# A change to a kernel

A Trainium2 kernel in raw Bass. Each change is traced through the code before it is run; then its result is given, and at the end why.

## The inputs

The reference program's inputs, by name, type and shape:

~~~text
x: float32 [6250, 256]
src: int32 [200000]
dst: int32 [200000]
L0_gnn_Wk: float32 [256, 256]
L0_gnn_bk: float32 [256]
L0_gnn_Wq: float32 [256, 256]
L0_gnn_bq: float32 [256]
L0_gnn_Wv: float32 [256, 256]
L0_gnn_bv: float32 [256]
L0_gnn_Wa: float32 [256, 256]
L0_gnn_ba: float32 [256]
L0_gnn_rel_att: float32 [8, 32, 32]
L0_gnn_rel_msg: float32 [8, 32, 32]
L0_gnn_rel_pri: float32 [8]
L0_gnn_skip: float32 []
L0_mix_kln_weight: float32 [8, 1, 32]
L0_mix_kln_bias: float32 [8, 1, 32]
L0_mix_vln_weight: float32 [8, 1, 32]
L0_mix_vln_bias: float32 [8, 1, 32]
L0_ffn_Wg: float32 [256, 8]
L0_ffn_bg: float32 [8]
L0_ffn_W1: float32 [8, 256, 1024]
L0_ffn_b1: float32 [8, 1024]
L0_ffn_W2: float32 [8, 1024, 256]
L0_ffn_b2: float32 [8, 256]
~~~

## The kernel

This version passes the check below. Parts that the changes do not touch are left out, as marked.

~~~python
from contextlib import ExitStack
import concourse.bass as bass
from concourse import mybir
F32 = mybir.dt.float32
I32 = mybir.dt.int32
U32 = mybir.dt.uint32
ALU = mybir.AluOpType
ACT = mybir.ActivationFunctionType
X = mybir.AxisListType.X
P = 128
N = 6250
E = 200000
D = 256
H = 8
DK = D // H
HALVES = D // P
NT = 50
RT = -(-N // P)
NP = NT * P
SLOTS = 8
GROUPS = 8
FAST = SLOTS * GROUPS
UNROLL = 3
BLOCKS = 13
EROWS = BLOCKS * P
SCHED = 512
SKIP = 65536.0
PASSES = -(-RT * GROUPS // UNROLL)
NEG = -1.0e30
LN_EPS = 1e-5
NE = 8
HID = 1024
HC = HID // P
TOK = 2 * P
PJ = 9
ATT = 30
SPL = 12
FFN = 12
def bcast(ap, dims):
    return ap.to_broadcast(dims)
def build(nc, a, out):
    kvd = nc.dram_tensor("kv_table", (NP, 2 * D), F32, kind="Internal").ap()
    xntd = nc.dram_tensor("xn_transposed", (NT, P, D), F32, kind="Internal").ap()
    aggd = nc.dram_tensor("aggregated", (NT, P, D), F32, kind="Internal").ap()
    rpd = nc.dram_tensor("row_pointers", ((NT + 1) * P, 1), I32, kind="Internal").ap()
    schedd = nc.dram_tensor("schedule", (SCHED, 1), I32, kind="Internal").ap()
    with ExitStack() as root:
        root.enter_context(nc.allow_non_contiguous_dma(reason="columns of a few thousand entries, once"))
        def sb(ctx, name, shape, dt=F32):
            return ctx.enter_context(nc.sbuf_tensor(name, shape, dt))
        def pb(ctx, name, shape, dt=F32):
            return ctx.enter_context(nc.psum_tensor(name, shape, dt))
        def sem(name):
            return root.enter_context(nc.semaphore(name))
        ident = sb(root, "ident", [P, P])
        ones = sb(root, "ones", [P, P])
        a_fold = sb(root, "a_fold", [P, HALVES, D])
        mix_w = sb(root, "mix_w", [P, HALVES, P])
        aba = sb(root, "aba", [P, D])
# ... lines 60 to 77 left out
        bias = sb(pro, "bias", [P, 3 * D])
# ... lines 79 to 175 left out
        w1 = sb(root, "w1", [P, NE, HALVES, HID])
        w2 = sb(root, "w2", [P, NE, HC, D])
        wg = sb(root, "wg", [P, HALVES, NE])
        b1 = sb(root, "b1", [P, NE * HC])
        b1r = sb(root, "b1r", [NE * HC, P])
        b2 = sb(root, "b2", [NE, D])
        bgb = sb(root, "bgb", [P, NE])
        iotae = sb(root, "iotae", [P, NE])
        fx = sb(root, "fx", [P, 2, D])
        fxnt = sb(root, "fxnt", [P, 2, HALVES, P])
        fagg = sb(root, "fagg", [P, 2, D])
        faggt = sb(root, "faggt", [P, 2, HALVES, P])
        x2 = sb(root, "x2", [P, 2, D])
        x3 = sb(root, "x3", [P, 2, D])
        x3t = sb(root, "x3t", [P, HALVES, TOK])
        fst = sb(root, "fst", [P, 2, 6])
        fmv = sb(root, "fmv", [P, 2, 2])
        frs = sb(root, "frs", [P, 2, 1])
        lg = sb(root, "lg", [P, 2, NE])
        top = sb(root, "top", [P, 2, 8])
        topi = sb(root, "topi", [P, 2, 8], U32)
        topf = sb(root, "topf", [P, 2, 8])
        gw = sb(root, "gw", [P, 2, 4])
        wd = sb(root, "wd", [P, 2, NE])
        wd2 = sb(root, "wd2", [P, 2, NE])
        wdt = sb(root, "wdt", [NE, 2, P])
        hid = sb(root, "hid", [P, 2, HC, TOK])
        ffn_ps = ExitStack()
        ps_h = pb(ffn_ps, "ps_h", [P, 4, 2, TOK])
        ps_y = pb(ffn_ps, "ps_y", [P, 2, 2, D])
        ps_a = pb(ffn_ps, "ps_a", [P, 2, D])
        ps_b = pb(ffn_ps, "ps_b", [P, 512])
        names = """pool_const w_in small_in first_in dve_pre dve_prj dve_att dve_pjl dve_attl dve_spt dve_spl dve_ffl ffn_step dve_step act_pre pe_pre
# ... lines 209 to 213 left out
            w_ffn w_ffns fx_in fagg_in fxn_in agt_ps agt_sb res_ps var2 std2 x3_ready x3_ps x3_sb gate_ps gate_d gate_e gate_n wd_ready wdt_ps wdt_sb
            b2_ps h_ps h_sb y_ps y_used out_ready outd in_free b1_ps ffn_const""".split()
        S = {n: sem(n) for n in names}
# ... lines 217 to 220 left out
        def chain(eng, s, i=0, per=0, first=0):
            n = [0]
            def link(ins, carry=False):
                n[0] += 1
                ins.then_inc(s, 1)
                eng.wait_ge(s, i * per + first + n[0])
                if carry:
                    eng.sem_inc(S["dve_step"], 1)
            link.n = n
            return link
# ... lines 231 to 233 left out
        def gather(pool, dst_ap, table, idx_ap, bound, s):
            pool.indirect_dma_start(out=dst_ap, out_offset=None, in_=table,
                                    in_offset=bass.IndirectOffsetOnAxis(ap=idx_ap, axis=0),
                                    bounds_check=bound, oob_is_err=False).then_inc(s, 16)
        def pool_wait(pool, s, value):
            pool.wait_ge(s, value)
            pool.sem_inc(S["pool_step"], 1)
        @block.sync
        def _(sp):
# ... lines 243 to 279 left out
            sp.sem_inc(S["agg_ready"], 1)
            sp.dma_start(wg[:, :, :], a["L0_ffn_Wg"].rearrange("(c p) n -> p c n", p=P)).then_inc(S["w_ffns"], 16)
            sp.dma_start(b1r[:, :], a["L0_ffn_b1"].rearrange("e (c p) -> (e c) p", p=P)).then_inc(S["w_ffns"], 16)
            sp.dma_start(b2[:, :], a["L0_ffn_b2"]).then_inc(S["w_ffns"], 16)
            sp.dma_start(bgb[:, :], a["L0_ffn_bg"].partition_broadcast(P)).then_inc(S["w_ffns"], 16)
            for e in range(NE):
                sp.dma_start(w1[:, e], a["L0_ffn_W1"][e].rearrange("(c p) n -> p c n", p=P)).then_inc(S["w_ffn"], 16)
                sp.dma_start(w2[:, e], a["L0_ffn_W2"][e].rearrange("(c p) n -> p c n", p=P)).then_inc(S["w_ffn"], 16)
            sp.sem_inc(S["x2_free"], 1)
            def load(i):
                sp.dma_start(fagg[:, :, :], aggd[bass.ds(2 * i, 2)].rearrange("t p f -> p t f")).then_inc(S["fx_in"], 16)
                sp.dma_start(fxnt[:, :, :, :], xntd[bass.ds(2 * i, 2)].rearrange("t p (c f) -> p t c f", c=HALVES))\
                    .then_inc(S["fx_in"], 16)
                sp.dma_start(fx[:, :, :], a["x"][bass.ds(2 * i * P, TOK), :].rearrange("(t p) f -> p t f", p=P))\
                    .then_inc(S["fx_in"], 16)
            def store(i):
                sp.wait_ge(S["out_ready"], i + 1)
                sp.dma_start(out[bass.ds(2 * i * P, TOK), :].rearrange("(t p) f -> p t f", p=P), x2[:, :, :])\
                    .then_inc(S["outd"], 16)
                sp.wait_ge(S["outd"], 16 * i + 16)
                sp.sem_inc(S["x2_free"], 1)
            load(0)
            with sp.Fori(0, NT // 2 - 1) as i:
                sp.wait_ge(S["in_free"], i + 1)
                load(i + 1)
                store(i)
            store(NT // 2 - 1)
            sp.wait_ge(S["outd"], 16 * (NT // 2))
        @block.gpsimd
        def _(pool):
            g = nc.gpsimd
            g.memset(ident[:, :], 0.0).then_inc(S["pool_const"], 1)
            g.memset(ones[:, :], 1.0).then_inc(S["pool_const"], 1)
            g.memset(rel[:, :, :, :], 0.0).then_inc(S["pool_const"], 1)
# ... lines 314 to 375 left out
            g.iota(topi[:, 0, :], [[1, NE]], base=0, channel_multiplier=0).then_inc(S["ffn_const"], 1)
        @block.tensor
        def _(pe):
# ... lines 379 to 409 left out
            nc.tensor.transpose(ps_small[0:NT, 0:P], deg_f[:, :], ident[:, :]).then_inc(S["pe_pre"], 1)
# ... lines 411 to 467 left out
            pe.wait_ge(S["agg_ready"], 1)
            pe.wait_ge(S["w_ffns"], 64)
            nc.tensor.transpose(ps_b[:, 0:NE * HC], b1r[:, :], ident[0:NE * HC, 0:NE * HC]).then_inc(S["b1_ps"], 1)
            pe.wait_ge(S["w_ffn"], 16 * 2 * NE)
            pe.wait_ge(S["ffn_const"], 2)
            with pe.Fori(0, NT // 2) as i:
                pe.wait_ge(S["fx_in"], 48 * i + 48)
                pe.wait_ge(S["ffn_step"], i + 1)
                for b in range(2):
                    for c in range(HALVES):
                        ins = nc.tensor.transpose(ps_a[:, b, c * P:(c + 1) * P], fagg[:, b, c * P:(c + 1) * P], ident[:, :])
                ins.then_inc(S["agt_ps"], 1)
                pe.wait_ge(S["agt_sb"], i + 1)
                for b in range(2):
                    for c in range(HALVES):
                        mm(ps_a[:, b, :], faggt[:, b, c, :], a_fold[:, c, :], start=(c == 0), stop=False, skip_group_check=True)
                    for c in range(HALVES):
                        ins = mm(ps_a[:, b, c * P:(c + 1) * P], fxnt[:, b, c, :], mix_w[:, c, :], start=False,
                                 stop=(c == 1), skip_group_check=True)
                ins.then_inc(S["res_ps"], 1)
                pe.wait_ge(S["x3_ready"], i + 1)
                for b in range(2):
                    for c in range(HALVES):
                        ins = nc.tensor.transpose(ps_a[:, c, b * P:(b + 1) * P], x3[:, b, c * P:(c + 1) * P], ident[:, :])
                ins.then_inc(S["x3_ps"], 1)
                pe.wait_ge(S["x3_sb"], i + 1)
                for b in range(2):
                    for c in range(HALVES):
                        ins = mm(ps_b[:, 64 + b * NE:64 + (b + 1) * NE], x3t[:, c, b * P:(b + 1) * P], wg[:, c, :],
                                 start=(c == 0), stop=(c == HALVES - 1), skip_group_check=True)
                ins.then_inc(S["gate_ps"], 1)
                def up(e):
                    for q in range(HC // 2):
                        pe.wait_ge(S["h_sb"], 32 * i + 4 * e + q + 1)
                        for j in range(2):
                            c0 = (2 * q + j) * P
                            for c in range(HALVES):
                                ins = mm(ps_h[:, q, j, :], w1[:, e, c, c0:c0 + P], x3t[:, c, :],
                                         start=(c == 0), stop=(c == HALVES - 1), skip_group_check=True)
                        ins.then_inc(S["h_ps"], 1)
                def down(e):
                    pe.wait_ge(S["h_sb"], 32 * i + 4 * (e + 1) + 4)
                    pe.wait_ge(S["y_used"], 8 * i + e + 1)
                    for b in range(2):
                        for c in range(HC):
                            ins = mm(ps_y[:, e % 2, b, :], hid[:, e % 2, c, b * P:(b + 1) * P], w2[:, e, c, :],
                                     start=(c == 0), stop=(c == HC - 1))
                    ins.then_inc(S["y_ps"], 1)
                up(0)
                for e in range(1, NE):
                    up(e)
                    down(e - 1)
                down(NE - 1)
                pe.wait_ge(S["wd_ready"], i + 1)
                for b in range(2):
                    ins = nc.tensor.transpose(ps_b[0:NE, 128 + b * P:128 + (b + 1) * P], wd[:, b, :], ident[:, :])
                ins.then_inc(S["wdt_ps"], 1)
                pe.wait_ge(S["wdt_sb"], i + 1)
                for b in range(2):
                    ins = mm(ps_a[:, b, :], wdt[:, b, :], b2[:, :], start=True, stop=True)
                ins.then_inc(S["b2_ps"], 1)
        @block.scalar
        def _(act):
# ... lines 531 to 573 left out
            act.wait_ge(S["agg_ready"], 1)
            act.wait_ge(S["b1_ps"], 1)
            ac(b1[:, :], ps_b[:, 0:NE * HC], ACT.Copy).then_inc(S["ffn_const"], 1)
            act.wait_ge(S["ffn_const"], 2)
            act.sem_inc(S["h_sb"], 4)
            with act.Fori(0, NT // 2) as i:
                act.wait_ge(S["agt_ps"], i + 1)
                ac(faggt[:, :, :, :], ps_a[:, :, :].rearrange("p b (c f) -> p b c f", c=HALVES), ACT.Copy).then_inc(S["agt_sb"], 1)
                act.wait_ge(S["var2"], i + 1)
                ac(frs[:, :, :], fmv[:, :, 1:2], ACT.Sqrt, bias=eps_ln).then_inc(S["std2"], 1)
                act.wait_ge(S["x3_ps"], i + 1)
                ac(x3t[:, :, :], ps_a[:, :, :], ACT.Copy).then_inc(S["x3_sb"], 1)
                act.wait_ge(S["gate_d"], i + 1)
                ac(gw[:, :, 1:2], gw[:, :, 0:1], ACT.Exp).then_inc(S["gate_e"], 1)
                for e in range(NE):
                    for q in range(HC // 2):
                        act.wait_ge(S["h_ps"], 32 * i + 4 * e + q + 1)
                        if e > 1:
                            act.wait_ge(S["y_ps"], 8 * i + e - 1)
                        for j in range(2):
                            c = 2 * q + j
                            ins = ac(hid[:, e % 2, c, :], ps_h[:, q, j, :], ACT.Gelu, bias=b1[:, e * HC + c:e * HC + c + 1])
                        ins.then_inc(S["h_sb"], 1)
                act.wait_ge(S["wdt_ps"], i + 1)
                ac(wdt[:, :, :], ps_b[0:NE, 128:128 + 2 * P].rearrange("p (b f) -> p b f", b=2), ACT.Copy).then_inc(S["wdt_sb"], 1)
        @block.vector
        def _(dve):
# ... lines 601 to 625 left out
            v.tensor_copy(a_fold[:, :, :], ps_small[:, :].rearrange("p (c n) -> p c n", c=HALVES)).then_inc(S["dve_pre"], 1)
# ... lines 627 to 754 left out
            def column(tab, t, w):
                return tab[:, bass.ds(t, 1), :].rearrange("p a f -> p (a f)")
            def e3(k):
                return ex[k][:, :].rearrange("p (s h) -> p s h", s=SLOTS)
            def heads(ap):
                return ap.rearrange("p (h d) -> p h d", h=H)
# ... lines 761 to 763 left out
            def scores(k):
                return red(ex[k][:, :], prod[:, :].rearrange("p (a d) -> p a d", d=DK), X, ALU.add)
            def mask(k, neg):
                return tt(e3(k), e3(k), bcast(neg.unsqueeze(2), [P, SLOTS, H]), ALU.add)
            def minus_max(k):
                return red(hneg[k][:, :], e3(k).rearrange("p s h -> p h s"), X, ALU.max, negate=True)
            def running(k, t):
                return tt(nmax[k][:, :], hneg[k][:, :], column(m_tab, t, H), ALU.min)
# ... lines 772 to 791 left out
            def tile_of(place):
                return place // GROUPS
# ... lines 794 to 895 left out
            dve.wait_ge(S["ffn_const"], 2)
            dve.wait_ge(S["w_ffns"], 64)
            link(v.tensor_copy(iotae[:, :], topi[:, 0, :]))
            dve.sem_inc(S["y_used"], 2)
            dve.sem_inc(S["ffn_step"], 1)
            with dve.Fori(0, NT // 2) as i:
                ln = chain(dve, S["dve_ffl"], i, FFN)
                dve.wait_ge(S["res_ps"], i + 1)
                dve.wait_ge(S["fx_in"], 48 * i + 48)
                dve.wait_ge(S["x2_free"], i + 1)
                ln(tt(x2[:, :, :], ps_a[:, :, :], fx[:, :, :], ALU.add))
                dve.sem_inc(S["in_free"], 1)
                ln(tt(x2[:, :, :], x2[:, :, :], bcast(aba[:, :].unsqueeze(1), [P, 2, D]), ALU.add))
                for b in pairs:
                    ins = v.bn_stats(fst[:, b, :], x2[:, b, :])
                ln(ins, carry=True)
                v.bn_aggr(fmv[:, 0, :], fst[:, 0, :])
                v.bn_aggr(fmv[:, 1, :], fst[:, 1, :]).then_inc(S["var2"], 1)
                dve.wait_ge(S["std2"], i + 1)
                ln(v.reciprocal(frs[:, :, :], frs[:, :, :]))
                for b in pairs:
                    ins = ts(x3[:, b, :], x2[:, b, :], fmv[:, b, 0:1], frs[:, b, :], ALU.subtract, ALU.mult)
                ins.then_inc(S["x3_ready"], 1)
                dve.wait_ge(S["gate_ps"], i + 1)
                ln(tt(lg[:, :, :], ps_b[:, 64:64 + 2 * NE].rearrange("p (b e) -> p b e", b=2),
                      bcast(bgb[:, :].unsqueeze(1), [P, 2, NE]), ALU.add), carry=True)
                for b in pairs:
                    ins = v.max(top[:, b, :], lg[:, b, :])
                ln(ins, carry=True)
                for b in pairs:
                    v.max_index(topi[:, b, :], top[:, b, :], lg[:, b, :])
                tt(gw[:, :, 0:1], top[:, :, 1:2], top[:, :, 0:1], ALU.subtract).then_inc(S["gate_d"], 1)
                dve.wait_ge(S["gate_d"], i + 1)
                ln(v.tensor_copy(topf[:, :, :], topi[:, :, :]))
                dve.wait_ge(S["gate_e"], i + 1)
                ln(ts(gw[:, :, 2:3], gw[:, :, 1:2], 1.0, None, ALU.add))
                ln(v.reciprocal(gw[:, :, 3:4], gw[:, :, 2:3]))
                ln(tt(gw[:, :, 2:3], gw[:, :, 1:2], gw[:, :, 3:4], ALU.mult))
                for b in pairs:
                    ts(wd[:, b, :], iotae[:, :], topf[:, b, 0:1], gw[:, b, 3:4], ALU.is_equal, ALU.mult)
                    ins = ts(wd2[:, b, :], iotae[:, :], topf[:, b, 1:2], gw[:, b, 2:3], ALU.is_equal, ALU.mult)
                ln(ins)
                tt(wd[:, :, :], wd[:, :, :], wd2[:, :, :], ALU.add).then_inc(S["wd_ready"], 1)
                dve.wait_ge(S["wd_ready"], i + 1)
                for e in range(NE):
                    dve.wait_ge(S["y_ps"], 8 * i + e + 1)
                    for b in pairs:
                        ins = stt(x2[:, b, :], ps_y[:, e % 2, b, :], wd[:, b, e:e + 1], x2[:, b, :], ALU.mult, ALU.add)
                    ins.then_inc(S["y_used"], 1)
                    dve.wait_ge(S["y_used"], 8 * i + e + 3)
                dve.wait_ge(S["b2_ps"], i + 1)
                ln(tt(x2[:, :, :], x2[:, :, :], ps_a[:, :, :], ALU.add))
                dve.sem_inc(S["out_ready"], 1)
                dve.sem_inc(S["ffn_step"], 1)
                assert ln.n[0] == FFN, ln.n[0]
def kernel(**inputs):
    import numpy as np
    import concourse.bacc as bacc
    from concourse.bass_utils import run_bass_kernel_spmd as run
    nc = bacc.Bacc("TRN2", target_bir_lowering=False, num_devices=1)
    arrays = {k: np.ascontiguousarray(v) for k, v in inputs.items()}
    arrays["x"] = np.concatenate([arrays["x"], np.zeros((NP - N, D), arrays["x"].dtype)])
    arrays["src"] = np.concatenate([arrays["src"], np.zeros(FAST, arrays["src"].dtype)]).reshape(-1, 1)
    arrays["dst"] = np.concatenate([arrays["dst"], np.full(EROWS * P - E, 1 << 20, arrays["dst"].dtype)]).reshape(EROWS, P)
    for k in arrays:
        if "ln_" in k:
            arrays[k] = arrays[k].reshape(-1)
    arrays["L0_gnn_skip"] = arrays["L0_gnn_skip"].reshape(1)
    dram = {k: nc.dram_tensor(k, v.shape, mybir.dt.from_np(v.dtype), kind="ExternalInput").ap() for k, v in arrays.items()}
    out = nc.dram_tensor("out", (NP, D), F32, kind="ExternalOutput").ap()
    build(nc, dram, out)
    r = run(nc, [arrays], core_ids=[0])
    return r.results[0]["out"][:N]
~~~

## The check

Each version is built for the chip and then run in the instruction-level simulator with its race detector on. The run must end, and the outputs must be finite and agree with the reference within bounds. A version can fail by a data race, a semaphore race, a deadlock, NaN or inf, wrong values, a read of memory that it has not written, or a refusal by the build. The simulator fills memory that was never written with NaN and refuses most reads of bytes that still belong to an earlier tile. The race detector takes semaphore waits and drains, with what follows from them, as order. Queue order serves between TensorE's matmuls and transposes, except in the row-tile case below; on another engine it does not order a compute instruction's write after an earlier compute instruction's read, whatever the distance. It also counts as data races, when nothing orders them, two engines on one PSUM bank and 32-partition quadrant, reads included; two matmuls from different row tiles of one tiling mode into one bank and quadrant; and two Pool instructions in which different Q7 cores both read or both write the same 16 partitions, the cores being counted from each operand's start partition. A wait on an engine's compute instruction covers its earlier compute instructions. Most reads of SBUF or PSUM bytes last written under another tensor's name are refused, padding included.

## Change 1, to the kernel above

~~~diff
--- before.py
+++ after.py
@@ -32,10 +32,15 @@
 HID = 1024
 HC = HID // P
 TOK = 2 * P
+NB = 5
+CAP = NP
+LEAST = -(-2 * NP // TOK)
+MOST = LEAST + NE
+TABLE = 64
 PJ = 9
 ATT = 30
 SPL = 12
-FFN = 12
+RTL = 18
 def bcast(ap, dims):
     return ap.to_broadcast(dims)
 def build(nc, a, out):
@@ -43,6 +48,9 @@
     xntd = nc.dram_tensor("xn_transposed", (NT, P, D), F32, kind="Internal").ap()
     aggd = nc.dram_tensor("aggregated", (NT, P, D), F32, kind="Internal").ap()
     rpd = nc.dram_tensor("row_pointers", ((NT + 1) * P, 1), I32, kind="Internal").ap()
+    x2d = nc.dram_tensor("residual", (NP, D), F32, kind="Internal").ap()
+    xsd = nc.dram_tensor("routed_rows", (NE * CAP + TOK, D), F32, kind="Internal").ap()
+    ysd = nc.dram_tensor("expert_rows", (MOST * TOK, D), F32, kind="Internal").ap()
     schedd = nc.dram_tensor("schedule", (SCHED, 1), I32, kind="Internal").ap()
     with ExitStack() as root:
         root.enter_context(nc.allow_non_contiguous_dma(reason="columns of a few thousand entries, once"))
@@ -178,41 +186,73 @@
         wg = sb(root, "wg", [P, HALVES, NE])
         b1 = sb(root, "b1", [P, NE * HC])
         b1r = sb(root, "b1r", [NE * HC, P])
-        b2 = sb(root, "b2", [NE, D])
+        b2b = sb(root, "b2b", [P, NE, D])
         bgb = sb(root, "bgb", [P, NE])
+        iota_i = sb(root, "iota_i", [P, NE], I32)
         iotae = sb(root, "iotae", [P, NE])
-        fx = sb(root, "fx", [P, 2, D])
-        fxnt = sb(root, "fxnt", [P, 2, HALVES, P])
-        fagg = sb(root, "fagg", [P, 2, D])
-        faggt = sb(root, "faggt", [P, 2, HALVES, P])
-        x2 = sb(root, "x2", [P, 2, D])
-        x3 = sb(root, "x3", [P, 2, D])
-        x3t = sb(root, "x3t", [P, HALVES, TOK])
-        fst = sb(root, "fst", [P, 2, 6])
-        fmv = sb(root, "fmv", [P, 2, 2])
-        frs = sb(root, "frs", [P, 2, 1])
-        lg = sb(root, "lg", [P, 2, NE])
-        top = sb(root, "top", [P, 2, 8])
-        topi = sb(root, "topi", [P, 2, 8], U32)
-        topf = sb(root, "topf", [P, 2, 8])
-        gw = sb(root, "gw", [P, 2, 4])
-        wd = sb(root, "wd", [P, 2, NE])
-        wd2 = sb(root, "wd2", [P, 2, NE])
-        wdt = sb(root, "wdt", [NE, 2, P])
-        hid = sb(root, "hid", [P, 2, HC, TOK])
-        ffn_ps = ExitStack()
-        ps_h = pb(ffn_ps, "ps_h", [P, 4, 2, TOK])
-        ps_y = pb(ffn_ps, "ps_y", [P, 2, 2, D])
-        ps_a = pb(ffn_ps, "ps_a", [P, 2, D])
-        ps_b = pb(ffn_ps, "ps_b", [P, 512])
-        names = """pool_const w_in small_in first_in dve_pre dve_prj dve_att dve_pjl dve_attl dve_spt dve_spl dve_ffl ffn_step dve_step act_pre pe_pre
+        region = sb(root, "region", [P, NE])
+        below = sb(root, "below", [P, P])
+        zrows = sb(root, "zrows", [P, 2, D])
+        route_w = sb(root, "route_w", [P, NT, 2])
+        rows_y = sb(root, "rows_y", [P, NT * 2])
+        route_r = sb(root, "route_r", [P, NT, 2], I32)
+        base = sb(root, "base", [P, NE])
+        route_f = sb(root, "route_f", [P, 2, NT * 2])
+        tf = sb(root, "tf", [P, 5, NE])
+        ti = sb(root, "ti", [P, 4, NE], I32)
+        fpos_ei = sb(root, "fpos_ei", [1, TABLE], I32)
+        frow = sb(root, "frow", [1, 3, TABLE])
+        trow = sb(root, "trow", [1, TABLE], I32)
+        cidx = [sb(root, f"cidx{b}", [P, 2], I32) for b in range(2)]
+        cy = [sb(root, f"cy{b}", [P, 2, D]) for b in range(2)]
+        cx = [sb(root, f"cx{b}", [P, D]) for b in range(2)]
+        rt = ExitStack()
+        fx = sb(rt, "fx", [P, NB, D])
+        fxnt = sb(rt, "fxnt", [P, NB, HALVES, P])
+        fagg = sb(rt, "fagg", [P, NB, D])
+        faggt = sb(rt, "faggt", [P, NB, HALVES, P])
+        x2 = sb(rt, "x2", [P, NB, D])
+        x3 = sb(rt, "x3", [P, NB, D])
+        x3t = sb(rt, "x3t", [P, NB, HALVES, P])
+        fst = sb(rt, "fst", [P, NB, 6])
+        fmv = sb(rt, "fmv", [P, NB, 2])
+        frs = sb(rt, "frs", [P, NB, 1])
+        lg = sb(rt, "lg", [P, NB, NE])
+        top = sb(rt, "top", [P, NB, 8])
+        topi = sb(rt, "topi", [P, NB, 8], U32)
+        topf = sb(rt, "topf", [P, NB, 8])
+        gw = sb(rt, "gw", [P, NB, 4])
+        pick = sb(rt, "pick", [P, 2, NB, NE])
+        both = sb(rt, "both", [P, NB, NE])
+        posn = sb(rt, "posn", [P, NB, NE])
+        prow = sb(rt, "prow", [P, 2, NB, NE])
+        rowf = sb(rt, "rowf", [P, 2, NB])
+        rowi = sb(rt, "rowi", [P, 2, NB], I32)
+        rt_ps = ExitStack()
+        ps_r = pb(rt_ps, "ps_r", [P, NB + 1, D])
+        ps_t2 = pb(rt_ps, "ps_t2", [P, NB + 1, D])
+        ps_b = pb(rt_ps, "ps_b", [P, 512])
+        rt_ps.close()
+        rt.close()
+        xp = ExitStack()
+        xs = sb(xp, "xs", [P, 2, D])
+        xst = sb(xp, "xst", [P, HALVES, TOK])
+        hid = sb(xp, "hid", [P, HC, TOK])
+        yst = sb(xp, "yst", [P, 2, D])
+        xp_ps = ExitStack()
+        ps_h = pb(xp_ps, "ps_h", [P, 4, 2, TOK])
+        ps_y = pb(xp_ps, "ps_y", [P, 2, 512])
+        ps_x = pb(xp_ps, "ps_x", [P, 2, D])
+        xp_ps.close()
+        xp.close()
+        names = """pool_const w_in small_in first_in dve_pre dve_prj dve_att dve_pjl dve_attl dve_spt dve_spl dve_rtl dve_cbl c_free0 c_free1 cx_in0 cx_in1 cy_in0 cy_in1 cr0 cr1 out0 out1 dve_step act_pre pe_pre
             block_ready rows_in start_ready start_out end_in window_in sched_ready sched_out sched_in prep_done
             tables_ready pool_step pool_ready
             xnt_ready kvst_ready st_free xnt_out kv_out x2_free x_in0 x_in1 x_free var_ready std_ready xn_ready xt_ps hss_ready hstd_ready
             nh_ready proj_ps gram_ps x_loaded prj_stored gram_done mix_ready
             va_ready vb_ready half_summed summed o_idx o_winin o_kvidx o_gath o_sready o_pready o_vready o_sum att_done agg_out agg_ready left
-            w_ffn w_ffns fx_in fagg_in fxn_in agt_ps agt_sb res_ps var2 std2 x3_ready x3_ps x3_sb gate_ps gate_d gate_e gate_n wd_ready wdt_ps wdt_sb
-            b2_ps h_ps h_sb y_ps y_used out_ready outd in_free b1_ps ffn_const""".split()
+            w_ffn w_ffns fx_in in_free agt_ps agt_sb res_ps var2 std2 x3_ready x3_ps x3_sb gate_ps gate_d gate_e both_ready rank_ps rows_ready scattered x2_ready x2_out route_done scat_free
+            tab_ready dve_tab zero_out xs_in xs_free xs_ps xs_sb h_ps h_sb hid_done y_ps y_used y_ready y_out y_free experts_done cx_in cidx_ready cy_in out_ready outd b1_ps b1_sb ffn_const""".split()
         S = {n: sem(n) for n in names}
         idx_ready = [sem(f"idx_ready{k}") for k in range(UNROLL)]
         gathered = [sem(f"gathered{k}") for k in range(UNROLL)]
@@ -280,31 +320,63 @@
             sp.sem_inc(S["agg_ready"], 1)
             sp.dma_start(wg[:, :, :], a["L0_ffn_Wg"].rearrange("(c p) n -> p c n", p=P)).then_inc(S["w_ffns"], 16)
             sp.dma_start(b1r[:, :], a["L0_ffn_b1"].rearrange("e (c p) -> (e c) p", p=P)).then_inc(S["w_ffns"], 16)
-            sp.dma_start(b2[:, :], a["L0_ffn_b2"]).then_inc(S["w_ffns"], 16)
             sp.dma_start(bgb[:, :], a["L0_ffn_bg"].partition_broadcast(P)).then_inc(S["w_ffns"], 16)
+            sp.dma_start(b2b[:, :, :], a["L0_ffn_b2"].partition_broadcast(P)).then_inc(S["w_ffns"], 16)
+            def load(i):
+                sp.dma_start(fagg[:, :, :], aggd[bass.ds(NB * i, NB)].rearrange("t p f -> p t f")).then_inc(S["fx_in"], 16)
+                sp.dma_start(fxnt[:, :, :, :], xntd[bass.ds(NB * i, NB)].rearrange("t p (c f) -> p t c f", c=HALVES))\
+                    .then_inc(S["fx_in"], 16)
+                sp.dma_start(fx[:, :, :], a["x"][bass.ds(NB * P * i, NB * P), :].rearrange("(t p) f -> p t f", p=P))\
+                    .then_inc(S["fx_in"], 16)
+            def store(i):
+                sp.wait_ge(S["x2_ready"], i + 1)
+                sp.dma_start(x2d[bass.ds(NB * P * i, NB * P), :].rearrange("(t p) f -> p t f", p=P), x2[:, :, :])\
+                    .then_inc(S["x2_out"], 16)
+                sp.wait_ge(S["x2_out"], 16 * i + 16)
+                sp.sem_inc(S["x2_free"], 1)
+            sp.sem_inc(S["x2_free"], 1)
+            load(0)
             for e in range(NE):
                 sp.dma_start(w1[:, e], a["L0_ffn_W1"][e].rearrange("(c p) n -> p c n", p=P)).then_inc(S["w_ffn"], 16)
                 sp.dma_start(w2[:, e], a["L0_ffn_W2"][e].rearrange("(c p) n -> p c n", p=P)).then_inc(S["w_ffn"], 16)
-            sp.sem_inc(S["x2_free"], 1)
-            def load(i):
-                sp.dma_start(fagg[:, :, :], aggd[bass.ds(2 * i, 2)].rearrange("t p f -> p t f")).then_inc(S["fx_in"], 16)
-                sp.dma_start(fxnt[:, :, :, :], xntd[bass.ds(2 * i, 2)].rearrange("t p (c f) -> p t c f", c=HALVES))\
-                    .then_inc(S["fx_in"], 16)
-                sp.dma_start(fx[:, :, :], a["x"][bass.ds(2 * i * P, TOK), :].rearrange("(t p) f -> p t f", p=P))\
-                    .then_inc(S["fx_in"], 16)
-            def store(i):
-                sp.wait_ge(S["out_ready"], i + 1)
-                sp.dma_start(out[bass.ds(2 * i * P, TOK), :].rearrange("(t p) f -> p t f", p=P), x2[:, :, :])\
-                    .then_inc(S["outd"], 16)
-                sp.wait_ge(S["outd"], 16 * i + 16)
-                sp.sem_inc(S["x2_free"], 1)
-            load(0)
-            with sp.Fori(0, NT // 2 - 1) as i:
+            with sp.Fori(0, NT // NB - 1) as i:
                 sp.wait_ge(S["in_free"], i + 1)
                 load(i + 1)
                 store(i)
-            store(NT // 2 - 1)
-            sp.wait_ge(S["outd"], 16 * (NT // 2))
+            store(NT // NB - 1)
+            sp.wait_ge(S["tab_ready"], 1)
+            for e in range(NE):
+                row = sp.value_load(ti[0:1, 2, e:e + 1], min_val=0, max_val=NE * CAP)
+                sp.dma_start(xsd[bass.ds(row, TOK), :].rearrange("(b p) f -> p b f", p=P), zrows[:, :, :])\
+                    .then_inc(S["zero_out"], 16)
+            for t in range(LEAST, MOST):
+                sp.dma_start(ysd[t * TOK:(t + 1) * TOK, :].rearrange("(b p) f -> p b f", p=P), zrows[:, :, :])\
+                    .then_inc(S["zero_out"], 16)
+            sp.wait_ge(S["zero_out"], 16 * (NE + MOST - LEAST))
+            sp.wait_ge(S["route_done"], 3)
+            def tile_row(f):
+                return sp.value_load(trow[0:1, bass.ds(f, 1)], min_val=0, max_val=NE * CAP - TOK)
+            def load_rows(f):
+                sp.wait_ge(S["xs_free"], f + 1)
+                sp.dma_start(xs[:, :, :], xsd[bass.ds(tile_row(f), TOK), :].rearrange("(b p) f -> p b f", p=P))\
+                    .then_inc(S["xs_in"], 16)
+            tiles = sp.value_load(ti[0:1, 3, 0:1], min_val=NE, max_val=MOST)
+            sp.sem_inc(S["y_free"], 1)
+            load_rows(0)
+            with sp.Fori(0, tiles) as f:
+                load_rows(f + 1)
+                sp.wait_ge(S["y_ready"], f + 1)
+                sp.dma_start(ysd[bass.ds(f * TOK, TOK), :].rearrange("(b p) f -> p b f", p=P), yst[:, :, :])\
+                    .then_inc(S["y_out"], 16)
+                sp.wait_ge(S["y_out"], 16 * f + 16)
+                sp.sem_inc(S["y_free"], 1)
+            sp.sem_inc(S["experts_done"], 1)
+            with sp.Fori(0, NT // 2) as i:
+                for b in range(2):
+                    sp.wait_ge(S[f"c_free{b}"], i + 1)
+                    sp.dma_start(cx[b][:, :], x2d[bass.ds((2 * i + b) * P, P), :]).then_inc(S[f"cx_in{b}"], 16)
+            sp.wait_ge(S["out0"], 16 * (NT // 2))
+            sp.wait_ge(S["out1"], 16 * (NT // 2))
         @block.gpsimd
         def _(pool):
             g = nc.gpsimd
@@ -373,7 +445,30 @@
                             gather(pool, kv[0][:, s, :], kvd, idx[0][:, s:s + 1], N - 1, S["o_gath"])
             pool.sem_inc(S["left"], 1)
             pool.wait_ge(S["agg_ready"], 1)
-            g.iota(topi[:, 0, :], [[1, NE]], base=0, channel_multiplier=0).then_inc(S["ffn_const"], 1)
+            g.iota(iota_i[:, :], [[1, NE]], base=0, channel_multiplier=0).then_inc(S["ffn_const"], 1)
+            g.iota(fpos_ei[:, :], [[1, TABLE]], base=0, channel_multiplier=0).then_inc(S["ffn_const"], 1)
+            g.memset(zrows[:, :, :], 0.0).then_inc(S["ffn_const"], 1)
+            g.memset(below[:, :], 1.0).then_inc(S["ffn_const"], 1)
+            pool.wait_ge(S["ffn_const"], 4)
+            g.affine_select(out=below[:, :], in_=below[:, :], compare_op=ALU.is_ge, fill=0.0, base=-1,
+                            pattern=[[1, P]], channel_multiplier=-1).then_inc(S["ffn_const"], 1)
+            pool.sem_inc(S["scat_free"], 1)
+            with pool.Fori(0, NT // NB) as i:
+                pool_wait(pool, S["rows_ready"], i + 1)
+                for b in range(NB):
+                    for j in range(2):
+                        pool.indirect_dma_start(out=xsd, out_offset=bass.IndirectOffsetOnAxis(ap=rowi[:, j, b:b + 1], axis=0),
+                                                in_=x3[:, b, :], in_offset=None, bounds_check=NE * CAP - 1,
+                                                oob_is_err=False).then_inc(S["scattered"], 16)
+                pool_wait(pool, S["scattered"], 32 * NB * i + 32 * NB)
+                pool.sem_inc(S["scat_free"], 1)
+            pool.sem_inc(S["route_done"], 1)
+            pool.wait_ge(S["experts_done"], 1)
+            with pool.Fori(0, NT // 2) as i:
+                for b in range(2):
+                    pool_wait(pool, S["cidx_ready"], 2 * i + b + 1)
+                    for j in range(2):
+                        gather(pool, cy[b][:, j, :], ysd, cidx[b][:, j:j + 1], MOST * TOK - 1, S[f"cy_in{b}"])
         @block.tensor
         def _(pe):
             mm = nc.tensor.matmul
@@ -468,64 +563,70 @@
             pe.wait_ge(S["agg_ready"], 1)
             pe.wait_ge(S["w_ffns"], 64)
             nc.tensor.transpose(ps_b[:, 0:NE * HC], b1r[:, :], ident[0:NE * HC, 0:NE * HC]).then_inc(S["b1_ps"], 1)
-            pe.wait_ge(S["w_ffn"], 16 * 2 * NE)
-            pe.wait_ge(S["ffn_const"], 2)
-            with pe.Fori(0, NT // 2) as i:
+            pe.wait_ge(S["ffn_const"], 5)
+            pe.wait_ge(S["b1_sb"], 1)
+            with pe.Fori(0, NT // NB) as i:
                 pe.wait_ge(S["fx_in"], 48 * i + 48)
-                pe.wait_ge(S["ffn_step"], i + 1)
-                for b in range(2):
+                for b in range(NB):
                     for c in range(HALVES):
-                        ins = nc.tensor.transpose(ps_a[:, b, c * P:(c + 1) * P], fagg[:, b, c * P:(c + 1) * P], ident[:, :])
+                        ins = nc.tensor.transpose(ps_t2[:, b, c * P:(c + 1) * P], fagg[:, b, c * P:(c + 1) * P], ident[:, :])
                 ins.then_inc(S["agt_ps"], 1)
                 pe.wait_ge(S["agt_sb"], i + 1)
-                for b in range(2):
+                for b in range(NB):
                     for c in range(HALVES):
-                        mm(ps_a[:, b, :], faggt[:, b, c, :], a_fold[:, c, :], start=(c == 0), stop=False, skip_group_check=True)
+                        mm(ps_r[:, b, :], faggt[:, b, c, :], a_fold[:, c, :], start=(c == 0), stop=False, skip_group_check=True)
                     for c in range(HALVES):
-                        ins = mm(ps_a[:, b, c * P:(c + 1) * P], fxnt[:, b, c, :], mix_w[:, c, :], start=False,
+                        ins = mm(ps_r[:, b, c * P:(c + 1) * P], fxnt[:, b, c, :], mix_w[:, c, :], start=False,
                                  stop=(c == 1), skip_group_check=True)
                 ins.then_inc(S["res_ps"], 1)
                 pe.wait_ge(S["x3_ready"], i + 1)
-                for b in range(2):
+                for b in range(NB):
                     for c in range(HALVES):
-                        ins = nc.tensor.transpose(ps_a[:, c, b * P:(b + 1) * P], x3[:, b, c * P:(c + 1) * P], ident[:, :])
+                        ins = nc.tensor.transpose(ps_t2[:, b, c * P:(c + 1) * P], x3[:, b, c * P:(c + 1) * P], ident[:, :])
                 ins.then_inc(S["x3_ps"], 1)
                 pe.wait_ge(S["x3_sb"], i + 1)
-                for b in range(2):
+                for b in range(NB):
                     for c in range(HALVES):
-                        ins = mm(ps_b[:, 64 + b * NE:64 + (b + 1) * NE], x3t[:, c, b * P:(b + 1) * P], wg[:, c, :],
+                        ins = mm(ps_b[:, b * NE:(b + 1) * NE], x3t[:, b, c, :], wg[:, c, :],
                                  start=(c == 0), stop=(c == HALVES - 1), skip_group_check=True)
                 ins.then_inc(S["gate_ps"], 1)
-                def up(e):
+                pe.wait_ge(S["both_ready"], i + 1)
+                sel = both[:, :, :].rearrange("p b e -> p (b e)")
+                mm(ps_b[:, 64:64 + NB * NE], below[:, :], sel, start=True, stop=True)
+                mm(ps_b[:, 128:128 + NB * NE], ones[:, :], sel, start=True, stop=True).then_inc(S["rank_ps"], 1)
+            pe.sem_inc(S["route_done"], 1)
+            pe.wait_ge(S["tab_ready"], 1)
+            pe.wait_ge(S["w_ffn"], 16 * 2 * NE)
+            pe.sem_inc(S["xs_free"], 1)
+            def turn(f):
+                pe.wait_ge(S["xs_in"], 16 * f + 16)
+                for b in range(2):
+                    for c in range(HALVES):
+                        ins = nc.tensor.transpose(ps_x[:, c, b * P:(b + 1) * P], xs[:, b, c * P:(c + 1) * P], ident[:, :])
+                ins.then_inc(S["xs_ps"], 1)
+            turn(0)
+            for e in range(NE):
+                n = pe.value_load(ti[0:1, 0, e:e + 1], min_val=1, max_val=CAP // TOK)
+                n0 = pe.value_load(ti[0:1, 1, e:e + 1], min_val=0, max_val=TABLE - 1)
+                with pe.Fori(0, n) as i:
+                    f = n0 + i
+                    pe.wait_ge(S["xs_sb"], f + 1)
                     for q in range(HC // 2):
-                        pe.wait_ge(S["h_sb"], 32 * i + 4 * e + q + 1)
+                        pe.wait_ge(S["h_sb"], 4 * f + q + 1)
                         for j in range(2):
                             c0 = (2 * q + j) * P
                             for c in range(HALVES):
-                                ins = mm(ps_h[:, q, j, :], w1[:, e, c, c0:c0 + P], x3t[:, c, :],
+                                ins = mm(ps_h[:, q, j, :], w1[:, e, c, c0:c0 + P], xst[:, c, :],
                                          start=(c == 0), stop=(c == HALVES - 1), skip_group_check=True)
                         ins.then_inc(S["h_ps"], 1)
-                def down(e):
-                    pe.wait_ge(S["h_sb"], 32 * i + 4 * (e + 1) + 4)
-                    pe.wait_ge(S["y_used"], 8 * i + e + 1)
+                    turn(f + 1)
+                    pe.wait_ge(S["h_sb"], 4 * f + 8)
                     for b in range(2):
+                        pe.wait_ge(S["y_used"], 2 * f + b + 1)
                         for c in range(HC):
-                            ins = mm(ps_y[:, e % 2, b, :], hid[:, e % 2, c, b * P:(b + 1) * P], w2[:, e, c, :],
+                            ins = mm(ps_y[:, b, 0:D], hid[:, c, b * P:(b + 1) * P], w2[:, e, c, :],
                                      start=(c == 0), stop=(c == HC - 1))
-                    ins.then_inc(S["y_ps"], 1)
-                up(0)
-                for e in range(1, NE):
-                    up(e)
-                    down(e - 1)
-                down(NE - 1)
-                pe.wait_ge(S["wd_ready"], i + 1)
-                for b in range(2):
-                    ins = nc.tensor.transpose(ps_b[0:NE, 128 + b * P:128 + (b + 1) * P], wd[:, b, :], ident[:, :])
-                ins.then_inc(S["wdt_ps"], 1)
-                pe.wait_ge(S["wdt_sb"], i + 1)
-                for b in range(2):
-                    ins = mm(ps_a[:, b, :], wdt[:, b, :], b2[:, :], start=True, stop=True)
-                ins.then_inc(S["b2_ps"], 1)
+                        ins.then_inc(S["y_ps"], 1)
         @block.scalar
         def _(act):
             ac = nc.scalar.activation
@@ -573,29 +674,46 @@
             act.sem_inc(S["left"], 1)
             act.wait_ge(S["agg_ready"], 1)
             act.wait_ge(S["b1_ps"], 1)
-            ac(b1[:, :], ps_b[:, 0:NE * HC], ACT.Copy).then_inc(S["ffn_const"], 1)
-            act.wait_ge(S["ffn_const"], 2)
-            act.sem_inc(S["h_sb"], 4)
-            with act.Fori(0, NT // 2) as i:
+            ac(b1[:, :], ps_b[:, 0:NE * HC], ACT.Copy).then_inc(S["b1_sb"], 1)
+            with act.Fori(0, NT // NB) as i:
                 act.wait_ge(S["agt_ps"], i + 1)
-                ac(faggt[:, :, :, :], ps_a[:, :, :].rearrange("p b (c f) -> p b c f", c=HALVES), ACT.Copy).then_inc(S["agt_sb"], 1)
+                ac(faggt[:, :, :, :], ps_t2[:, 0:NB, :].rearrange("p b (c f) -> p b c f", c=HALVES), ACT.Copy)\
+                    .then_inc(S["agt_sb"], 1)
                 act.wait_ge(S["var2"], i + 1)
                 ac(frs[:, :, :], fmv[:, :, 1:2], ACT.Sqrt, bias=eps_ln).then_inc(S["std2"], 1)
                 act.wait_ge(S["x3_ps"], i + 1)
-                ac(x3t[:, :, :], ps_a[:, :, :], ACT.Copy).then_inc(S["x3_sb"], 1)
+                ac(x3t[:, :, :, :], ps_t2[:, 0:NB, :].rearrange("p b (c f) -> p b c f", c=HALVES), ACT.Copy)\
+                    .then_inc(S["x3_sb"], 1)
                 act.wait_ge(S["gate_d"], i + 1)
                 ac(gw[:, :, 1:2], gw[:, :, 0:1], ACT.Exp).then_inc(S["gate_e"], 1)
-                for e in range(NE):
+            act.wait_ge(S["tab_ready"], 1)
+            act.wait_ge(S["route_done"], 3)
+            act.sem_inc(S["h_sb"], 4)
+            def turned(f):
+                act.wait_ge(S["xs_ps"], f + 1)
+                ac(xst[:, :, :], ps_x[:, :, :], ACT.Copy).then_inc(S["xs_sb"], 1)
+            turned(0)
+            act.sem_inc(S["xs_free"], 1)
+            for e in range(NE):
+                n = act.value_load(ti[0:1, 0, e:e + 1], min_val=1, max_val=CAP // TOK)
+                n0 = act.value_load(ti[0:1, 1, e:e + 1], min_val=0, max_val=TABLE - 1)
+                with act.Fori(0, n) as i:
+                    f = n0 + i
                     for q in range(HC // 2):
-                        act.wait_ge(S["h_ps"], 32 * i + 4 * e + q + 1)
-                        if e > 1:
-                            act.wait_ge(S["y_ps"], 8 * i + e - 1)
+                        act.wait_ge(S["h_ps"], 4 * f + q + 1)
                         for j in range(2):
                             c = 2 * q + j
-                            ins = ac(hid[:, e % 2, c, :], ps_h[:, q, j, :], ACT.Gelu, bias=b1[:, e * HC + c:e * HC + c + 1])
+                            ins = ac(hid[:, c, :], ps_h[:, q, j, :], ACT.Gelu, bias=b1[:, e * HC + c:e * HC + c + 1])
                         ins.then_inc(S["h_sb"], 1)
-                act.wait_ge(S["wdt_ps"], i + 1)
-                ac(wdt[:, :, :], ps_b[0:NE, 128:128 + 2 * P].rearrange("p (b f) -> p b f", b=2), ACT.Copy).then_inc(S["wdt_sb"], 1)
+                    turned(f + 1)
+                    act.sem_inc(S["xs_free"], 1)
+            with act.Fori(0, NT // 2) as i:
+                for b in range(2):
+                    act.wait_ge(S[f"cr{b}"], i + 1)
+                    act.dma_start(out[bass.ds((2 * i + b) * P, P), :], cx[b][:, :]).then_inc(S[f"out{b}"], 16)
+                for b in range(2):
+                    act.wait_ge(S[f"out{b}"], 16 * i + 16)
+                    act.sem_inc(S[f"c_free{b}"], 1)
         @block.vector
         def _(dve):
             v = nc.vector
@@ -893,61 +1011,135 @@
             link(tt(acc4, acc4, bcast(z_tab[:, :, :].rearrange("p t h -> p (t h)").unsqueeze(2), [P, NT * H, DK]), ALU.mult))
             dve.sem_inc(S["att_done"], 1)
             dve.wait_ge(S["agg_ready"], 1)
-            dve.wait_ge(S["ffn_const"], 2)
+            dve.wait_ge(S["ffn_const"], 5)
             dve.wait_ge(S["w_ffns"], 64)
-            link(v.tensor_copy(iotae[:, :], topi[:, 0, :]))
-            dve.sem_inc(S["y_used"], 2)
-            dve.sem_inc(S["ffn_step"], 1)
-            with dve.Fori(0, NT // 2) as i:
-                ln = chain(dve, S["dve_ffl"], i, FFN)
+            link(v.tensor_copy(iotae[:, :], iota_i[:, :]))
+            link(ts(region[:, :], iotae[:, :], float(CAP), None, ALU.mult))
+            link(v.memset(base[:, :], 0.0))
+            tiles_b = range(NB)
+            with dve.Fori(0, NT // NB) as i:
+                ln = chain(dve, S["dve_rtl"], i, RTL)
                 dve.wait_ge(S["res_ps"], i + 1)
                 dve.wait_ge(S["fx_in"], 48 * i + 48)
                 dve.wait_ge(S["x2_free"], i + 1)
-                ln(tt(x2[:, :, :], ps_a[:, :, :], fx[:, :, :], ALU.add))
+                ln(tt(x2[:, :, :], ps_r[:, 0:NB, :], fx[:, :, :], ALU.add))
                 dve.sem_inc(S["in_free"], 1)
-                ln(tt(x2[:, :, :], x2[:, :, :], bcast(aba[:, :].unsqueeze(1), [P, 2, D]), ALU.add))
-                for b in pairs:
+                ln(tt(x2[:, :, :], x2[:, :, :], bcast(aba[:, :].unsqueeze(1), [P, NB, D]), ALU.add))
+                dve.sem_inc(S["x2_ready"], 1)
+                for b in tiles_b:
                     ins = v.bn_stats(fst[:, b, :], x2[:, b, :])
                 ln(ins, carry=True)
-                v.bn_aggr(fmv[:, 0, :], fst[:, 0, :])
-                v.bn_aggr(fmv[:, 1, :], fst[:, 1, :]).then_inc(S["var2"], 1)
+                for b in tiles_b:
+                    ins = v.bn_aggr(fmv[:, b, :], fst[:, b, :])
+                ins.then_inc(S["var2"], 1)
                 dve.wait_ge(S["std2"], i + 1)
                 ln(v.reciprocal(frs[:, :, :], frs[:, :, :]))
-                for b in pairs:
+                dve.wait_ge(S["scat_free"], i + 1)
+                for b in tiles_b:
                     ins = ts(x3[:, b, :], x2[:, b, :], fmv[:, b, 0:1], frs[:, b, :], ALU.subtract, ALU.mult)
                 ins.then_inc(S["x3_ready"], 1)
                 dve.wait_ge(S["gate_ps"], i + 1)
-                ln(tt(lg[:, :, :], ps_b[:, 64:64 + 2 * NE].rearrange("p (b e) -> p b e", b=2),
-                      bcast(bgb[:, :].unsqueeze(1), [P, 2, NE]), ALU.add), carry=True)
-                for b in pairs:
+                ln(tt(lg[:, :, :], ps_b[:, 0:NB * NE].rearrange("p (b e) -> p b e", b=NB),
+                      bcast(bgb[:, :].unsqueeze(1), [P, NB, NE]), ALU.add), carry=True)
+                for b in tiles_b:
                     ins = v.max(top[:, b, :], lg[:, b, :])
                 ln(ins, carry=True)
-                for b in pairs:
-                    v.max_index(topi[:, b, :], top[:, b, :], lg[:, b, :])
+                for b in tiles_b:
+                    ins = v.max_index(topi[:, b, :], top[:, b, :], lg[:, b, :])
                 tt(gw[:, :, 0:1], top[:, :, 1:2], top[:, :, 0:1], ALU.subtract).then_inc(S["gate_d"], 1)
                 dve.wait_ge(S["gate_d"], i + 1)
                 ln(v.tensor_copy(topf[:, :, :], topi[:, :, :]))
+                for j in range(2):
+                    ins = tt(pick[:, j], bcast(iotae[:, :].unsqueeze(1), [P, NB, NE]),
+                             bcast(topf[:, :, j:j + 1], [P, NB, NE]), ALU.is_equal)
+                ln(ins)
+                tt(both[:, :, :], pick[:, 0], pick[:, 1], ALU.add).then_inc(S["both_ready"], 1)
                 dve.wait_ge(S["gate_e"], i + 1)
                 ln(ts(gw[:, :, 2:3], gw[:, :, 1:2], 1.0, None, ALU.add))
                 ln(v.reciprocal(gw[:, :, 3:4], gw[:, :, 2:3]))
-                ln(tt(gw[:, :, 2:3], gw[:, :, 1:2], gw[:, :, 3:4], ALU.mult))
+                v.tensor_copy(route_w[:, bass.ds(NB * i, NB), 0:1], gw[:, :, 3:4])
+                tt(route_w[:, bass.ds(NB * i, NB), 1:2], gw[:, :, 1:2], gw[:, :, 3:4], ALU.mult)
+                dve.wait_ge(S["rank_ps"], i + 1)
+                for b in tiles_b:
+                    tt(posn[:, b, :], ps_b[:, 64 + b * NE:64 + (b + 1) * NE], base[:, :], ALU.add)
+                    ln(tt(base[:, :], ps_b[:, 128 + b * NE:128 + (b + 1) * NE], base[:, :], ALU.add))
+                ln(tt(posn[:, :, :], posn[:, :, :], bcast(region[:, :].unsqueeze(1), [P, NB, NE]), ALU.add))
+                for j in range(2):
+                    ins = tt(prow[:, j], pick[:, j], posn[:, :, :], ALU.mult)
+                ln(ins)
+                ln(red(rowf[:, :, :], prow[:, :, :, :], X, ALU.add))
+                v.tensor_copy(route_f[:, 0, bass.ds(2 * NB * i, 2 * NB)].rearrange("p (t j) -> p j t", j=2), rowf[:, :, :])
+                v.tensor_copy(rowi[:, :, :], rowf[:, :, :]).then_inc(S["rows_ready"], 1)
+                assert ln.n[0] == RTL, ln.n[0]
+            cnt, tn, tend, gain, zr = (tf[:, j, :] for j in range(5))
+            dve.wait_ge(S["rows_ready"], NT // NB)
+            link(ts(cnt, base[:, :], float(TOK - 1), None, ALU.add))
+            link(v.tensor_copy(ti[:, 0, :], cnt))
+            link(ts(ti[:, 1, :], ti[:, 0, :], TOK.bit_length() - 1, None, ALU.logical_shift_right))
+            link(v.tensor_copy(tn, ti[:, 1, :]))
+            link(ts(tn, tn, 1.0, None, ALU.max))
+            link(v.tensor_tensor_scan(tend, ones[:, 0:NE], tn, 0.0, ALU.mult, ALU.add))
+            link(ts(gain, tn, -float(TOK), float(CAP), ALU.mult, ALU.add))
+            link(tt(zr, region[:, :], base[:, :], ALU.add))
+            v.tensor_copy(ti[:, 0, :], tn)
+            v.tensor_copy(ti[:, 2, :], zr)
+            v.tensor_copy(ti[:, 3, 0:1], tend[:, NE - 1:NE])
+            link(tt(ti[:, 1, :], tend, tn, ALU.subtract))
+            pos_f, row_f, add_f = (frow[0:1, j, :] for j in range(3))
+            link(v.tensor_copy(pos_f, fpos_ei[:, :]))
+            link(ts(row_f, pos_f, float(TOK), None, ALU.mult))
+            for e in range(NE - 1):
+                link(ts(add_f, pos_f, tend[0:1, e:e + 1], gain[0:1, e:e + 1], ALU.is_ge, ALU.mult))
+                link(tt(row_f, row_f, add_f, ALU.add))
+            link(ts(add_f, pos_f, tend[0:1, NE - 1:NE], None, ALU.is_lt))
+            link(tt(row_f, row_f, add_f, ALU.mult))
+            link(v.tensor_copy(trow[:, :], row_f))
+            dve.sem_inc(S["route_done"], 1)
+            dve.sem_inc(S["tab_ready"], 1)
+            for e in range(NE - 1):
+                link(ts(route_f[:, 1, :], route_f[:, 0, :], float(CAP * (e + 1)), gain[:, e:e + 1], ALU.is_ge, ALU.mult))
+                if e == 0:
+                    link(tt(rows_y[:, :], route_f[:, 0, :], route_f[:, 1, :], ALU.subtract))
+                else:
+                    link(tt(rows_y[:, :], rows_y[:, :], route_f[:, 1, :], ALU.subtract))
+            link(v.tensor_copy(route_r[:, :, :].rearrange("p t j -> p (t j)"), rows_y[:, :]))
+            dve.sem_inc(S["y_used"], 2)
+            dve.wait_ge(S["route_done"], 3)
+            for e in range(NE):
+                n = dve.value_load(ti[0:1, 0, e:e + 1], min_val=1, max_val=CAP // TOK)
+                n0 = dve.value_load(ti[0:1, 1, e:e + 1], min_val=0, max_val=TABLE - 1)
+                with dve.Fori(0, n) as i:
+                    f = n0 + i
+                    dve.wait_ge(S["y_free"], f + 1)
+                    for b in pairs:
+                        dve.wait_ge(S["y_ps"], 2 * f + b + 1)
+                        tt(yst[:, b, :], ps_y[:, b, 0:D], b2b[:, e, :], ALU.add).then_inc(S["y_used"], 1)
+                    dve.wait_ge(S["y_used"], 2 * f + 4)
+                    dve.sem_inc(S["y_ready"], 1)
+            dve.wait_ge(S["experts_done"], 1)
+            dve.sem_inc(S["c_free0"], 1)
+            dve.sem_inc(S["c_free1"], 1)
+            def combine(b, i):
+                dve.wait_ge(S[f"cy_in{b}"], 32 * i + 32)
+                dve.wait_ge(S[f"cx_in{b}"], 16 * i + 16)
+                for j in range(2):
+                    w = route_w[:, bass.ds(2 * i + b, 1), j:j + 1].rearrange("p a j -> p (a j)")
+                    stt(cx[b][:, :], cy[b][:, j, :], w, cx[b][:, :], ALU.mult, ALU.add)\
+                        .then_inc(S["dve_cbl" if j == 0 else f"cr{b}"], 1)
+                    if j == 0:
+                        dve.wait_ge(S["dve_cbl"], 2 * i + b + 1)
+                dve.wait_ge(S[f"cr{b}"], i + 1)
+            def next_rows(b, t):
+                v.tensor_copy(cidx[b][:, :], route_r[:, bass.ds(t, 1), :].rearrange("p a j -> p (a j)"))\
+                    .then_inc(S["cidx_ready"], 1)
+            next_rows(0, 0)
+            next_rows(1, 1)
+            with dve.Fori(0, NT // 2 - 1) as i:
                 for b in pairs:
-                    ts(wd[:, b, :], iotae[:, :], topf[:, b, 0:1], gw[:, b, 3:4], ALU.is_equal, ALU.mult)
-                    ins = ts(wd2[:, b, :], iotae[:, :], topf[:, b, 1:2], gw[:, b, 2:3], ALU.is_equal, ALU.mult)
-                ln(ins)
-                tt(wd[:, :, :], wd[:, :, :], wd2[:, :, :], ALU.add).then_inc(S["wd_ready"], 1)
-                dve.wait_ge(S["wd_ready"], i + 1)
-                for e in range(NE):
-                    dve.wait_ge(S["y_ps"], 8 * i + e + 1)
-                    for b in pairs:
-                        ins = stt(x2[:, b, :], ps_y[:, e % 2, b, :], wd[:, b, e:e + 1], x2[:, b, :], ALU.mult, ALU.add)
-                    ins.then_inc(S["y_used"], 1)
-                    dve.wait_ge(S["y_used"], 8 * i + e + 3)
-                dve.wait_ge(S["b2_ps"], i + 1)
-                ln(tt(x2[:, :, :], x2[:, :, :], ps_a[:, :, :], ALU.add))
-                dve.sem_inc(S["out_ready"], 1)
-                dve.sem_inc(S["ffn_step"], 1)
-                assert ln.n[0] == FFN, ln.n[0]
+                    combine(b, i)
+                    next_rows(b, 2 * i + 2 + b)
+            for b in pairs:
+                combine(b, NT // 2 - 1)
 def kernel(**inputs):
     import numpy as np
     import concourse.bacc as bacc
~~~

### Trace

1. The diff, in order.
- Constants: `NB = 5`, `CAP` 6400, `LEAST` 50, `MOST` 58, `TABLE` 64, `RTL = 18`.
- DRAM: `x2d`, `xsd` (51456 rows), `ysd` (14848 rows).
- SBUF: root tables (`base`, `region`, `ti`, `tf`, `trow`, `route_*`, `cidx`, `cy`, `cx`), then group `rt` closed and group `xp` placed on the same bytes. PSUM: `ps_r` banks 0-2, `ps_t2` 3-5, `ps_b` 6, overlaid by `ps_h` 0-3, `ps_y` 4-5, `ps_x` 6.
- Sync: loads of 5 tiles, store to `x2d`, zero rows, expert tile loads and stores, `cx` loads.
- Pool: constants, scatters to `xsd`, gathers from `ysd`.
- Tensor: routing, rank matmuls, expert loops of dynamic length.
- Scalar: copies, Gelu, output DMAs.
- Vector: routing with positions and a running `base`, tables, bias add, combine.

2. Do the counts agree? `RTL`: x2 two (2), stats 3, reciprocal 4, lg 5, max 6, topf 7, pick 8, gw 9 and 10, base five times (15), posn 16, prow 17, red 18. The assert holds. `w_ffns`: wg, b1r, bgb, b2b give 64, matching `wait_ge(S["w_ffns"], 64)`. `ffn_const`: two iotas and two memsets give 4, affine_select gives 5; the waits are 4 and 5.

3. Overlay of `xp` on `rt`. `route_done` gets one increment each from Pool (after `scattered`), PE and DVE. Sync, ACT and DVE wait for 3. PE's first `ps_x` write waits `xs_in` 16, which Sync issues only after `route_done` 3. Sync has waited `x2_out` itself, and the last ACT access in `rt` is Exp, whose `gate_e` DVE waits for. `xs`, `xst`, `hid` and `yst` are each written whole under their own names before being read. The overlay is ordered.

4. PSUM in routing, trip i. PE transposes into `ps_t2`, ACT reads it, PE waits `agt_sb`; the x3 transposes wait `x3_ready`, and their ACT read is closed by `x3_sb`. `ps_r` is read by DVE before `x3_ready`, which PE has waited before the next trip's matmuls. In `ps_b`, gate logits are read by DVE before `both_ready`, and only then do the rank matmuls write columns 64 and 128. The b1 transpose in bank 6 is closed by `pe.wait_ge(S["b1_sb"], 1)`. No bank is shared at one time.

5. Routing on Vector, first trip, i=0, after `dve.wait_ge(S["rank_ps"], i + 1)`:
`tt(posn[:, b, :], ps_b[...], base[:, :], ALU.add)`
`ln(tt(base[:, :], ps_b[...], base[:, :], ALU.add))`
For b=0 the first instruction reads all of `base` and carries no increment. The second writes all of `base`. Is anything waited for between them? `ln` puts its increment on the second instruction and waits after it, so that wait comes too late to order the pair. The `rank_ps` wait stands before both. For b=1 the posn read follows the wait on the previous base write, so the read after write is sound, but the same unwaited pair repeats. It repeats for b=4 and in trips 5 and 9: 50 pairs in all. The check states that queue order on an engine other than TensorE does not order a write after an earlier read. Both instructions touch the same 32 bytes per partition, SBUF `base`.

6. Could the pair count as one in-place instruction? The base update alone is in place and harmless. The posn read is a separate instruction. Its output `posn` is not an input of the update, and no line of the kernel adds a wait between the two either. The question stays open and becomes a finding: an unordered read and write of `base`.

7. Other same-engine places on Vector. `tt(both...)` follows `ln(ins)` on pick. The `route_w` writes read `gw` after the linked reciprocal. The `ti[:, 0, :]` rewrite comes after the shift that read it was linked, and `ti[:, 1, :]` after the linked copy to `tn`. `rowi` is rewritten only after `scat_free`. Each of these has its wait.

8. Tables. With counts n_e, `ti` row 1 first holds (n+255)>>8, which is copied to `tn` and there raised to at least 1; `tend` is the running sum. At position tend_0 the row is 256·tn_0 + 6400 − 256·tn_0 = 6400, the region of expert 1. `rows_y` subtracts the same gains. The tiles total at most 58, so `trow[58]` exists in 64, and past the end `is_lt` gives row 0. Row 50944 is the greatest, equal to the `max_val`. The values close.

9. Zero rows against scatters. Sync zeroes 256 rows from region+base after `tab_ready`, while Pool's last scatters may be in flight. The scatters go below region+base of their own expert, so actual rows are disjoint unless an expert takes more than 6144 rows. That depends on data. Whether the detector takes an indirect write as the whole tensor is not shown. This is only a possible second race.

10. Expert pipeline. `h_sb` starts at 4; for f=0 the up matmuls need 1 to 4, and down needs 8, after four pairs of Gelus. `xs_free` is 1 from PE, then ACT makes it 2 after `turned(0)`, which frees `load_rows(1)`. PE's `turn(1)` waits `xs_in` 32 and ACT's `turned(1)` follows the Gelus, so no cycle forms. `y_used` starts at 2; PE needs 1 and 2 at f=0, 3 and 4 at f=1; DVE waits 4 at the end of f=0. The next Gelu into `hid` waits `h_ps`, which PE gives after its previous down matmuls; matmuls complete in program order as the Trainium skill's page "TensorE: Matmul & The Clock Gate" states. The last `turn(tiles)` is fed by the final `load_rows`.

11. Combine. `cx[b]` is reloaded only after `c_free{b}`, given once ACT has waited `out{b}`. `cy[b]` and `cidx[b]` are reused after `cy_in{b}` and `cr{b}` waits. Ordered.

12. Space: the grown part is mainly 35 KiB of `rt`, 8 KiB of `b2b` and 6 KiB of `cx`/`cy`, against a `hid` that moves into the overlay. The total cannot be formed because root lines are left out.

13. Weighing. The tables, counters and overlay hold up. The pair on `base` is unordered on every schedule and is met in the first routing trip, before tables, zero rows or experts. The possible scatter race comes later and is uncertain. The forecast is a data race on `base` between the `posn` read and the following update.

Verdict before the run: it fails with a data race (chance of passing: 7 in 100).

### Result

The version passed the check.

## Why change 1 passed

A near version failed with a data race:

~~~text
RaceCondition: Single-core race (core 0)
WRITE(cy0) without proper synchronization with prior op WRITE(xst) which is Activation instruction #3802, but this WRITE is only synchronized with Activation instructions through #3801. The current op is SDMA packets on SWDGE queue 0 (qPoolDynamic) engines 0,1,2,3,4,5,6,7,8,9,10,11,12,13,14,15 (#2797 on engine 0).
Prior Instruction I-2917 : ACT Activation wait:S[xs_ps]>=R[Activation_tmp_2914] out=[dt.float32@xst_set:[[512, 128], [1, 512]]] in=[dt.float32@ps_x_set:[[512, 128], [1, 512]], 0, 1, 0] func=ActivationFunctionType.Copy  update:S[xs_sb]++1
[cut]
~~~

From that version to this one (the hunks that bear on the fault; 7 others are left out):

~~~diff
--- before.py
+++ after.py
@@ -194,11 +195,16 @@
         zrows = sb(root, "zrows", [P, 2, D])
         route_w = sb(root, "route_w", [P, NT, 2])
+        rows_y = sb(root, "rows_y", [P, NT * 2])
         route_r = sb(root, "route_r", [P, NT, 2], I32)
         base = sb(root, "base", [P, NE])
-        tf = sb(root, "tf", [1, 8, NE])
-        ti = sb(root, "ti", [1, 4, NE], I32)
+        route_f = sb(root, "route_f", [P, 2, NT * 2])
+        tf = sb(root, "tf", [P, 5, NE])
+        ti = sb(root, "ti", [P, 4, NE], I32)
         fpos_ei = sb(root, "fpos_ei", [1, TABLE], I32)
         frow = sb(root, "frow", [1, 3, TABLE])
         trow = sb(root, "trow", [1, TABLE], I32)
+        cidx = [sb(root, f"cidx{b}", [P, 2], I32) for b in range(2)]
+        cy = [sb(root, f"cy{b}", [P, 2, D]) for b in range(2)]
+        cx = [sb(root, f"cx{b}", [P, D]) for b in range(2)]
         rt = ExitStack()
         fx = sb(rt, "fx", [P, NB, D])
@@ -240,7 +246,4 @@
         xp_ps.close()
         xp.close()
-        cidx = [sb(root, f"cidx{b}", [P, 2], I32) for b in range(2)]
-        cy = [sb(root, f"cy{b}", [P, 2, D]) for b in range(2)]
-        cx = [sb(root, f"cx{b}", [P, D]) for b in range(2)]
         names = """pool_const w_in small_in first_in dve_pre dve_prj dve_att dve_pjl dve_attl dve_spt dve_spl dve_rtl dve_cbl c_free0 c_free1 cx_in0 cx_in1 cy_in0 cy_in1 cr0 cr1 out0 out1 dve_step act_pre pe_pre
             block_ready rows_in start_ready start_out end_in window_in sched_ready sched_out sched_in prep_done
~~~

The easiest place to break is the storage of the combine buffers. In the last trip ACT runs `turned(f + 1)`, which writes `xst` and increments `xs_sb`, but PE waits `xs_sb` only up to the last real tile. That final write therefore has no waiter. `experts_done` follows only the stores of `yst`, so it does not cover that copy either.

The near version created `cidx`, `cy` and `cx` after `xp.close()`, on bytes that the `xp` group had used, those of `xst` among them. Its message says so: `WRITE(cy0)` by a gather on the SWDGE queue, against `WRITE(xst)`, instruction #3802, with ordering only through #3801.

Here `cy = [sb(root, f"cy{b}", [P, 2, D]) for b in range(2)]` stands before `rt = ExitStack()`, so the overlay starts after `cy`. The last copy into `xst` is still unwaited, but nothing writes those bytes afterwards.

The `base` pair is in this version and was not reported. Why is not shown. A likely reading is that the update itself reads `base`, and that this newer read stands in for the earlier one. On the chip, the Trainium skill (VectorE: DVE Perf Modes) has inputs consumed before the drain and TensorE as the only reordering engine (TensorE: Matmul & The Clock Gate), which supports the order.

The trace in hindsight. Steps 5 and 6 went wrong, and step 13 took the forecast of a race on `base` from them. Step 5 found `tt(posn[:, b, :], ..., base[:, :], ALU.add)` before the unwaited `ln(tt(base[:, :], ..., base[:, :], ALU.add))`. The facts and the 50 pairs recount correctly, and the check's stated rule does call for a race. The run reported none, so that rule as worded and the result disagree. Step 6 called the in-place read "harmless" and assumed that it could not affect how the pair is judged. The printed code shows that read, but no line shows how the detector treats it.

No step visited what follows the overlay. Step 3 closed only `rt` against `xp`, and step 11 only the reuse of `cx`, `cy` and `cidx` among themselves. Step 10 noted that the last `turn(tiles)` is fed, without asking who waits for ACT's last `xs_sb`. The order of the `sb(root, ...)` lines and `rt = ExitStack()` would have closed that risk. Step 9's possible race was not reported in this run; its disjointness below 6144 rows for an expert stands.

To carry over. When a pipelined loop prefetches one stage past its end, find who waits for that last write, and check that no buffer allocated after the scope closes reuses its bytes. An unwaited read followed by an in-place update on one VectorE queue is not, on this result, certain to be reported.
